# A change to a kernel

A Trainium2 kernel in raw Bass. Each change is traced through the code before it is run; then its result is given, and at the end why.

## The inputs

The reference program's inputs, by name, type and shape:

~~~text
L0_attn_x: float32 [8, 512, 128]
L0_attn_ln1_w: float32 [128]
L0_attn_Wq: float32 [128, 128]
L0_attn_Wk: float32 [128, 128]
L0_attn_Wv: float32 [128, 128]
L0_attn_rel_bias: float32 [32, 16]
L0_attn_scale: float32 [16]
L0_attn_Wo: float32 [128, 128]
L0_attn_ln2_w: float32 [128]
L0_attn_W1: float32 [128, 512]
L0_attn_W2: float32 [512, 128]
L0_ffn_router_w: float32 [8, 128]
L0_ffn_gate_w: float32 [8, 352, 128]
L0_ffn_up_w: float32 [8, 352, 128]
L0_ffn_down_w: float32 [8, 128, 352]
~~~

## The kernel

This version passes the check below. Parts that the changes do not touch are left out, as marked.

~~~python
from contextlib import ExitStack
import numpy as np
import concourse.bass as bass
from concourse import mybir
ALU = mybir.AluOpType
ACT = mybir.ActivationFunctionType
AX = mybir.AxisListType.X
F32 = mybir.dt.float32
BF16 = mybir.dt.bfloat16
I32 = mybir.dt.int32
P = 128
# ... lines 12 to 18 stand in the diff
NU = UNITS * GROUPS
LN_EPS = 1e-5
# ... lines 21 to 23 left out
PE_AT = (dict(val=1, turn0=4, turn1=8, xt=-5, qk0=-4, qk1=-2, rx=3, logits=4, vsum=1, o0=3, o1=3, yt=5, wo=6, zt=7, h0=8, h1=9, h2=10, h3=10, ffn_a=12, ffn=13, count=6, peel00=5, peel01=6, peel10=9, peel11=10),
    dict(rx=0, logits=1, vsum=0, count=3, o0=1, o1=2, yt=3, wo=5, zt=6, h0=7, h1=7, h2=7, h3=7, ffn_a=8, ffn=8))
ACT_AT = (dict(val=2, seed=1, xt=-6, qk0=-5, qk1=-2, out0=12, out1=1, rx=2, rexp=6, yt=4, ysq=12, zt=7, h0=8, h1=9, h2=10, h3=10, xb2=3, part0=4, half0=4, last0=6, part1=8, half1=9, last1=10, xar=-7, xa=1),
    dict(out1=0, rx=0, xb2=2, rexp=3, yt=4, zt=6, ysq=6, h0=6, h1=6, h2=7, h3=7, xa=3))
DVE_AT = (dict(norm0=-3, norm1=1, norm2=1, lg=2, top2=3, top2b=3, vsum=0, o0=1, o1=1, wo=4, ffn=13, astat=13, place=5, place2=6, tab0=6, tab1=6, tab2=9, ln=16, xstat=16, xb=19),
    dict(lg=1, top2=1, top2b=2, vsum=0, place=3, place2=3, tab0=4, tab1=17, tab2=21, o0=1, o1=2, wo=5, ffn=8, astat=9, ln=12, xstat=13, xb=15))
POOL_AT = (dict(far=9, yroot=11, aroot=14, xroot=19, sc0=5, sc1=10, sc2=13, sc3=17, sc4=22, sc5=22, sc6=23, sc7=23),
    dict(yroot=6, aroot=9, xroot=9, sc0=0, sc1=5, sc2=8, sc3=10, sc4=11, sc5=11, sc6=11, sc7=11))
# ... lines 32 to 38 stand in the diff
ROUTE_USES = ("rx", "logits", "count")
def bucket_starts(buckets, max_distance):
# ... lines 41 to 44 left out
    of = np.where(d < exact, d, np.minimum(big, buckets - 1))
    return [int(d[np.argmax(of >= r)]) for r in range(exact, buckets)]
def block_kernel(nc, x_d, ln1_d, wq_d, wk_d, wv_d, rel_d, scale_d, wo_d, ln2_d, w1_d, w2_d,
                 router_d, gate_d, up_d, down_d, out_d):
    NB, S, D = x_d.shape
    BUCKETS, H = rel_d.shape
    DH = D // H
    HID = w1_d.shape[1]
    E, I, _ = gate_d.shape
# ... lines 54 to 56 left out
    HC = HID // P
# ... lines 58 to 62 left out
    WEXP = 2 * I + len(IC) * P
    starts = bucket_starts(BUCKETS, 128)
    assert (S, D, DH, T, H) == (512, P, 8, 4, 16)
    UNUSED = STILES - 2 * NTOK // P
    LAST_ROW = DUMMY + (UNUSED - 1) * P
    assert UNUSED <= E
    slots_d = nc.dram_tensor("slots", [E * REGION + E * P, ROW], F32)
# ... lines 70 to 78 stand in the diff
        def sem(name):
            return ctx.enter_context(nc.semaphore(name))
# ... lines 81 to 83 left out
        arena = sb("arena", [P, WALL0 + E * WEXP])
        KS = arena[:, 0:4096].bitcast(BF16).rearrange("p (h t) -> p h t", h=H)
        QS = arena[:, 4096:8192].bitcast(BF16).rearrange("p (h t) -> p h t", h=H)
        TAB = arena[:, 8192:14336].rearrange("p (h c) -> p h c", h=H)
        V2 = [arena[:, at:at + 2048].rearrange("p (t c) -> p t c", t=T) for at in (WALL0, 14336)]
        V2F = [arena[:, at:at + 1024].rearrange("p (t c) -> p t c", t=2) for at in (WALL0 + 2048, 16384)]
        EB = [arena[:, 17408 + 1024 * u:17408 + 1024 * (u + 1)] for u in range(UNITS)]
        PP = arena[:, WALL0 + 3072:WALL0 + 4608].bitcast(BF16).rearrange("p (m c s) -> p m c s", m=2, c=3)
        QK = arena[:, WALL0 + 4608:WALL0 + 5632].rearrange("p (t c) -> p t c", t=T)
        SQ = arena[:, WALL0 + 5632:WALL0 + 6656].rearrange("p (t c) -> p t c", t=T)
        XAR = arena[:, WALL0 + 6656:WALL0 + 7168].rearrange("p (t c) -> p t c", t=T)
        XART = arena[:, WALL0 + 7168:WALL0 + 7680]
        WALL = arena[:, WALL0:WALL0 + E * WEXP]
        assert E * WEXP >= 7680
        WQKV = sb("WQKV", [P, 3 * D])
        WO = sb("WO", [P, D])
        W1 = sb("W1", [P, HID])
        W2 = sb("W2", [P, HC, D])
        RT = sb("RT", [P, E])
        LNW = sb("LNW", [P, 2])
        SCB = sb("SCB", [P, H])
        IDN = sb("IDN", [P, P])
        NIB = sb("NIB", [P, P], BF16)
        TRI = sb("TRI", [P, P])
        ONES = sb("ONES", [P, P])
# ... lines 109 to 115 left out
        XSUM = sb("XSUM", [P, NB])
# ... lines 117 to 120 left out
        YN = sb("YN", [P, T, D])
        YT = sb("YT", [P, S])
        Y = sb("Y", [P, T, D])
        VROW = sb("VROW", [1, D])
        ZT = sb("ZT", [P, S])
        H1T = sb("H1T", [P, HC, S])
# ... lines 127 to 137 left out
        XB = [XBA[:, r] for r in range(2)]
        XBT = sb("XBT", [P, S])
        R = 2 * T
# ... lines 141 to 156 left out
        NTE = sb("NTE", [P, E], I32)
        NTF = sb("NTF", [P, 4, E])
# ... lines 159 to 168 stand in the diff
        SCM = sb("SCM", [P, 2, max(FIRST, EARLY - FIRST, STILES - EARLY), E])
        XGA = sb("XGA", [P, INNER * ROW])
        YSA = sb("YSA", [P, INNER * D])
        XGB = arena[:, 8192:8192 + (RING - INNER) * ROW]
        YSB = arena[:, 8192 + (RING - INNER) * ROW:8192 + (RING - INNER) * (ROW + D)]
# ... lines 174 to 176 left out
        WST = [a[:, 512 * k:512 * (k + 1)] for a, n in ((YSA, 2), (XGA, 2), (WSX, 3)) for k in range(n)]
        NST = len(WST)
# ... lines 179 to 181 left out
        WSEL = [arena[:, 2 * I * r:2 * I * (r + 1)] for r in range(4)]
        MOE0 = 4 * 2 * I
        XGT = [arena[:, MOE0 + P * r:MOE0 + P * (r + 1)] for r in range(2)]
        SGB = [arena[:, MOE0 + 2 * P + NIC * P * r:MOE0 + 2 * P + NIC * P * (r + 1)] for r in range(2)]
# ... lines 186 to 192 stand in the diff
        x_in = [sem(f"x_in{i}") for i in range(4)]
        w_in = sem("w_in")
        rel_in = sem("rel_in")
        w2_in = sem("w2_in")
        const_rdy = sem("const_rdy")
# ... lines 198 to 206 stand in the diff
        var_rdy = sem("var_rdy")
        rseed_rdy = sem("rseed_rdy")
# ... lines 209 to 266 left out
        assert EARLY * P <= 2 * (NTOK - 2 * S) - E * (P - 1)
        assert FIRST * P <= 2 * (NTOK - 4 * S) - E * (P - 1)
        block = ctx.enter_context(nc.Block())
        x_v = x_d.rearrange("b (i p) d -> p (b i) d", p=P)
        out_v = out_d.rearrange("b (i p) d -> p (b i) d", p=P)
        N_W, N_REL, N_W2 = 5, 3, 4
# ... lines 273 to 278 stand in the diff
                          key=PE_AT[body >= NB].get)
        def use1(body, k):
            return sum(len(uses(c)) for c in range(body)) + uses(body).index(k)
        def bank1(body, k):
            return M1S[use1(body, k) % 2]
# ... lines 284 to 289 left out
        def due(v, b, n):
            c, r = divmod(NU * b + n - v, NU)
# ... lines 292 to 294 left out
        FY = [arena[:, 1024 * r:1024 * (r + 1)].rearrange("p (k t d) -> p k t d", k=2, t=T) for r in range(NB)]
        SUMS = [SC[:, 0, 0:512], SC[:, 0, 512:1024], SC[:, 1, 0:512], SC[:, 1, 512:1024], M0[:, :], OA[:, :], M1S[0][:, :], M1S[1][:, :]]
# ... lines 297 to 335 left out
        def mul_first(eng, g, u):
            e = EB[u].rearrange("p (j c) -> p j c", j=2)
            h0 = col(g, 2 * u)
            tab = TAB[:, h0:h0 + 3:2, :].rearrange("p j (a c) -> p j a c", a=3)[:, :, 0:3:2, :]
            v = e[:, :, 0:256].rearrange("p j (a c) -> p j a c", a=2)
            return eng.tensor_tensor(v, v, tab, ALU.mult)
        def mul_mid(eng, g, u):
            e = EB[2 + u].rearrange("p (j c) -> p j c", j=2)
            h0 = col(g, 2 * u)
# ... lines 345 to 347 left out
        def store(sp, b):
            if b in OUT_POOL:
                sp.wait_ge(f_out[1], OUT_POOL.index(b) + 1)
            else:
                sp.wait_ge(f_out[0], OUT_VECTOR.index(b) + 1)
# ... lines 353 to 358 left out
        def lots_at(b, n):
            u = NU * b + n
            first, second = NU * (NB - 2) + WEIGHTS_AT[0], NU * (NB - 1) + WEIGHTS_AT[1]
# ... lines 362 to 370 left out
        def _(sp):
# ... lines 372 to 374 left out
            with nc.allow_non_contiguous_dma(reason="small vectors"):
# ... lines 376 to 379 left out
                sp.dma_start(RB[:, :], rel_d.rearrange("r h -> h r")).then_inc(rel_in, 16)
                sp.dma_start(SCP[:, :], scale_d.rearrange("(h a) -> h a", a=1)).then_inc(rel_in, 16)
                sp.dma_start(NWB[:, 0:H], bass.AP(scale_d.tensor, scale_d.offset, [[0, P], [1, H]])).then_inc(rel_in, 16)
# ... lines 383 to 386 left out
                sp.dma_start(RT[:, :], router_d.rearrange("e h -> h e")).then_inc(w2_in, 16)
# ... lines 388 to 404 stand in the diff
                    sp.wait_ge(wt_full, i - NST + 1)
# ... lines 406 to 412 left out
            def stack(b):
# ... lines 414 to 421 left out
                def rows(h0, n, done):
                    at = 2 * r * 3 * P * S + h0 * S
                    sp.wait_ge(parts_out[0], 16 * (b + 1))
                    for c in range(3):
                        sp.dma_start(QS[24 * c:24 * c + 24, h0:h0 + n, :],
                                     bass.AP(parts_d, at + c * P * S, [[H * S, DH], [0, 3], [1, n * S]])
                                     ).then_inc(done, 16)
                    sp.wait_ge(parts_out[1], 16 * (b + 1))
                    for c in range(3):
                        sp.dma_start(KS[24 * c:24 * c + 24, h0:h0 + n, :],
                                     bass.AP(parts_d, at + 3 * P * S, [[H * S, DH], [P * S, 3], [1, n * S]])
                                     ).then_inc(done, 16)
                for half in range(2):
                    if b == NB - 1 and half:
                        for i in range(NHI, NHI + 4):
                            stage(i)
                    if b > 0:
                        sp.wait_ge(qk_done, NU * (b - 1) + NU // 2 * (half + 1))
# ... lines 440 to 446 stand in the diff
            sp.wait_ge(dummy_rdy, 2)
# ... lines 448 to 453 left out
            def load(s, r, it):
# ... lines 455 to 461 left out
                sp.dma_start(XG[r][:, :], slots_d.ap()[bass.ds(row, P), :]).then_inc(xg_in[r], 16)
# ... lines 463 to 466 left out
            for s in range(EARLY):
# ... lines 468 to 474 left out
                if PADS_AT <= s < PADS_AT + E:
                    row = sp.value_load(PADI[0:1, s - PADS_AT:s - PADS_AT + 1], min_val=0, max_val=DUMMY)
                    e = s - PADS_AT
                    sp.dma_start(slots_d.ap()[bass.ds(row, P), :], pads_d.ap()[P * e:P * (e + 1), :]).then_inc(pad_out, 16)
# ... lines 479 to 494 left out
        def _(pe):
# ... lines 496 to 501 left out
            def turn4(bank, src):
                for t in range(T):
                    mm = pe.transpose(bank[:, P * t:P * (t + 1)], src[:, t, :], IDN[:, :])
                return mm
            def keep_busy(n, bank=M1S[1]):
                for _ in range(n):
                    pe.matmul(bank[:, 0:2 * P], IDN[:, :], IDN[:, :].unsqueeze(1).broadcast_to([P, 2, P]), start=True, stop=True)
            def pre_xt(b):
                take0(b, 0)
                pe.wait_ge(xar_rdy, b + 1)
                turn4(M0, XAR).then_inc(m0_full, 1)
            def pre_qk(b, i):
                take0(b, 1 + i)
                if b == 0 and i == 0:
                    pe.wait_ge(wq_rdy, 1)
                for k in range(2):
                    t = 2 * i + k
                    mm = pe.matmul(M0[:, 2 * D * k:2 * D * (k + 1)], XART[:, P * t:P * (t + 1)], WQKV[:, 0:2 * D], start=True, stop=True)
                mm.then_inc(m0_full, 1)
            def pre_val(b):
                take0(b, 3)
                for t in range(T):
                    mm = pe.matmul(M0[:, D * t:D * (t + 1)], XART[:, P * t:P * (t + 1)], WQKV[:, 2 * D:3 * D], start=True, stop=True)
                mm.then_inc(m0_full, 1)
            def pre_turn(b, m):
                take0(b, 4 + m)
                pe.wait_ge(qk_norm, b + 1)
                for t in range(T):
# ... lines 530 to 542 stand in the diff
                    pe.wait_ge(nib_rdy, 1)
# ... lines 544 to 551 stand in the diff
                    pe.wait_ge(kq_first, 16 * 6)
                elif u == 0 and (g % 2 == 0 or b == 0 and g == 1):
                    pe.wait_ge(kq_in[g // 2], 16 * 6 * (b + 1))
                s = SC[:, n % 2, :]
                if u < 2:
                    for i in range(2):
                        h = HG * g + 2 * u + i
                        mm = pe.matmul(s[:, 512 * i:512 * i + 512], KS[0:ROWS, h, 0:P], QS[0:ROWS, h, :], start=True, stop=True)
                elif u < 4:
                    for i in range(2):
                        h = HG * g + 2 * (u - 2) + i
                        pe.matmul(s[:, 512 * i:512 * i + 384], KS[0:ROWS, h, P:2 * P], QS[0:ROWS, h, P:4 * P], start=True, stop=True)
                        mm = pe.matmul(s[:, 512 * i + 384:512 * i + 512], KS[0:ROWS, h, 3 * P:4 * P], QS[0:ROWS, h, 3 * P:4 * P],
                                       start=True, stop=True)
                else:
                    for i in range(4):
                        h = HG * g + i
                        mm = pe.matmul(s[:, 256 * i:256 * i + 256], KS[0:ROWS, h, 2 * P:3 * P], QS[0:ROWS, h, 2 * P:4 * P],
                                       start=True, stop=True)
                mm.then_inc(qk_done, 1)
            def pv(b, g, vals, t, q0, n, probs, first=False, last=False):
                for j in range(4):
                    h = col(g, j)
                    mm = pe.matmul(OA[32 * j:32 * j + 32, q0:q0 + n], vals[:, t, 32 * h:32 * h + 32], probs(j),
# ... lines 576 to 604 left out
            def ffn(body, tiles):
# ... lines 606 to 608 left out
                for t in tiles:
                    for c in range(HC):
                        mm = pe.matmul(M1[:, P * t:P * (t + 1)], H1T[:, c, P * t:P * (t + 1)], W2[:, c, :],
                                       start=c == 0, stop=c == HC - 1)
                return mm
            def on_m1(body, k):
# ... lines 615 to 617 left out
                if k in ("o0", "o1"):
                    pe.wait_ge(o_out, 2 * b + 2)
                    for i in range(2):
                        t = 2 * int(k[1]) + i
                        for bank in range(2):
                            mm = pe.transpose(M1[:, 256 * i + P * bank:256 * i + P * (bank + 1)],
                                              OS[:, bank, P * t:P * (t + 1)], IDN[:, :])
                elif k == "vsum":
                    mm = pe.matmul(M1[0:1, 0:P], XSUM[:, b:b + 1], WQKV[:, 2 * D:3 * D], start=True, stop=True)
                elif k == "yt":
                    pe.wait_ge(yn_rdy, b + 1)
                    mm = turn4(M1, YN)
                elif k == "wo":
# ... lines 631 to 633 left out
                    for t in range(T):
                        mm = pe.matmul(M1[:, P * t:P * (t + 1)], YT[:, P * t:P * (t + 1)], WO[:, :], start=True, stop=True)
                elif k == "zt":
                    pe.wait_ge(*drained(body, "wo"))
                    mm = turn4(M1, Y)
                elif k in ("h0", "h1", "h2", "h3"):
# ... lines 640 to 643 left out
                    mm = pe.matmul(M1[:, :], W1[:, P * c:P * (c + 1)], ZT[:, :], start=True, stop=True)
                elif k == "ffn":
                    mm = ffn(body, range(T // 2, T))
                elif k == "rx":
                    pe.wait_ge(xb_rdy, b + 1)
                    for t in range(T):
                        mm = pe.transpose(M1[:, P * t:P * (t + 1)], XB[b % 2][:, t, 0, 0:D], IDN[:, :])
                elif k == "logits":
                    pe.wait_ge(*drained(body, "rx"))
                    for t in range(T):
                        mm = pe.matmul(M1[:, E * t:E * (t + 1)], XBT[:, P * t:P * (t + 1)], RT[:, :], start=True, stop=True)
                else:
                    pe.wait_ge(route_m, b // 2 + 1)
                    pe.matmul(M1[:, 0:R * E], TRI[:, :], MM[:, :, :].rearrange("p t e -> p (t e)"), start=True, stop=False,
                              skip_group_check=True)
                    for t in range(R):
                        mm = pe.matmul(M1[:, E * (t + 1):E * (R + 1)], ONES[:, :],
                                       MM[:, t, :].unsqueeze(1).broadcast_to([P, R - t, E]), start=False, stop=t == R - 1,
                                       skip_group_check=True)
                mm.then_inc(full1(body, k)[0], 1)
            def weights(i):
# ... lines 665 to 669 left out
                for j, (kind, a, c) in enumerate(lots[i]):
                    i0, k = IC[c] if kind == "d" else (P * j, P)
                    mm = pe.transpose(M0[0:k, P * j:P * (j + 1)], WST[i % NST][:, i0:i0 + k], IDN[:, :])
                mm.then_inc(wt_full, 1)
            def xt(s, r, nload):
                pe.wait_ge(xg_in[r % RING], nload)
                pe.wait_ge(xt_rdy, s)
                pe.transpose(M0[:, 0:P], XG[r % RING][:, 0:D], IDN[:, :]).then_inc(xt_full, 1)
            def gu(s, r):
# ... lines 679 to 681 left out
                for m in range(2):
                    for c, (i0, n) in enumerate(IC):
                        mm = pe.matmul(SC[0:n, r % 2, 512 * m + P * c:512 * m + P * (c + 1)], WSEL[s % 4][:, I * m + i0:I * m + i0 + n],
                                       XGT[r % 2], start=True, stop=True)
                    mm.then_inc((gate_full, up_full)[m], 1)
            def down(s, r, off):
# ... lines 688 to 690 left out
                for c, (i0, n) in enumerate(IC):
                    mm = pe.matmul(OA[:, 0:P], HTB[r % 2][0:n, P * c:P * (c + 1)],
                                   WALL[0:n, bass.ds(off + 2 * I + P * c, P)], start=c == 0, stop=c == NIC - 1)
                mm.then_inc(y_full, 1)
# ... lines 695 to 703 left out
            def early(s):
                if s == 0:
                    pe.wait_ge(table_rdy, 1)
                    pe.wait_ge(exp_done, NU * NB)
                    pe.wait_ge(wt_free, NWT)
                    pe.wait_ge(xg_in[0], 16)
                    pe.transpose(M0[:, 0:P], XG[0][:, 0:D], IDN[:, :]).then_inc(xt_full, 1)
                if s == 1:
                    pe.wait_ge(o_out, 2 * NB)
                if s == FIRST:
# ... lines 714 to 739 stand in the diff
                for n in positions(b):
# ... lines 741 to 746 stand in the diff
                            pv23(*before)
                        if u == 2 and b < NB or n == 0 and b == NB:
# ... lines 749 to 753 left out
                    for m in range(2):
                        if 1 <= due(PRE[f"turn{m}"], b, n) < NB:
                            pre_turn(due(PRE[f"turn{m}"], b, n), m)
                        for k in range(2):
                            if 1 <= due(PRE[f"peel{m}{k}"], b, n) < NB:
                                peel(due(PRE[f"peel{m}{k}"], b, n), m, k)
                    if 2 <= due(PRE["xt"], b, n) < NB:
                        pre_xt(due(PRE["xt"], b, n))
                    for i in range(2):
                        if 2 <= due(PRE[f"qk{i}"], b, n) < NB:
                            pre_qk(due(PRE[f"qk{i}"], b, n), i)
# ... lines 765 to 777 left out
            for b in BY_TENSOR:
                pe.wait_ge(yt_in[b], 16)
                for k in range(2):
                    mm = pe.matmul(SUMS[b], IDN[:, :], FY[b][:, k, :, :].rearrange("p t d -> p (t d)"), start=k == 0, stop=k == 1)
                mm.then_inc(sum_full, 1)
        @block.scalar
        def _(act):
            def exp_unit(b, n):
                u = n % UNITS
                act.wait_ge(qk_done, NU * b + n + 1)
# ... lines 788 to 790 left out
                act.activation(EB[u], SC[:, n % 2, :], ACT.Exp).then_inc(exp_done, 1)
            def pre_copy(b, k):
                act.wait_ge(m0_full, USES0 * b + k + 1)
                if k == 0:
                    act.activation(XART[:, :], M0[:, :], ACT.Copy, accum_out=XSUM[:, b:b + 1]).then_inc(m0_free, 1)
                    return
                if k < 3:
                    if k == 1 and b >= 1:
                        act.wait_ge(ss_rdy, b)
                    ts = slice(2 * (k - 1), 2 * k)
                    act.activation(QK[:, ts, :], M0[:, :], ACT.Copy)
                    act.activation(SQ[:, ts, :], M0[:, :], ACT.Square).then_inc(m0_free, 1)
                    return
                if b == 0:
                    act.wait_ge(v2_const, 2)
                if b >= 2:
                    act.wait_ge(pv_done, 12 * (b - 1))
                v2 = V2[b % 2].rearrange("p t (n s) -> p t n s", s=64)
                v = M0[:, :].rearrange("p (t n a d) -> p t n a d", t=T, a=2, d=DH)
                act.activation(v2[:, :, :, 0:8], v[:, :, :, 0, :], ACT.Copy)
                act.activation(v2[:, :, :, 48:56], v[:, :, :, 1, :], ACT.Copy).then_inc(m0_free, 1)
            def root_seeds(b):
# ... lines 813 to 817 left out
                act.activation(RSQ[:, :], RSQ[:, :], ACT.Exp, scale=-0.5).then_inc(seed_rdy, 1)
            def x_seeds(k):
# ... lines 820 to 824 left out
                act.activation(RSR[:, :, n0:n1], RSR[:, :, n0:n1], ACT.Exp, scale=-0.5).then_inc(rseed_rdy, 1)
# ... lines 826 to 850 left out
            def out_bank(b, bank):
                act.wait_ge(pv_done, 12 * b + 6 * (bank + 1))
                if b > 0:
                    act.wait_ge(*full1(b, "o1"))
                act.activation(OS[:, bank, :], OA[:, :], ACT.Copy).then_inc(o_out, 1)
            def evac(body, k):
                act.wait_ge(*full1(body, k))
                dst, func = {"yt": (YT[:, :], ACT.Copy), "zt": (ZT[:, :], ACT.Copy),
                             "rx": (XBT[:, :], ACT.Copy)}.get(k) or (H1T[:, int(k[1]), :], ACT.Relu)
# ... lines 860 to 863 left out
            def silu(s, r):
                act.wait_ge(gate_full, s + 1)
                for k, c0, c1 in CHUNKS:
                    ins = act.activation(SGB[r % 2][0:k, c0:c1], SC[0:k, r % 2, c0:c1], ACT.Silu)
                ins.then_inc(sg_rdy, 1)
            def evac_y(s, r):
                act.wait_ge(y_full, s + 1)
                act.activation(YS[r % RING], OA[:, 0:P], ACT.Copy, scale=XG[r % RING][:, D:D + 1]).then_inc(ys_rdy, 1)
            def step(s, r):
                if s + 1 < STILES:
                    evac_x(s + 1, r + 1)
                if s < STILES:
# ... lines 876 to 885 stand in the diff
            xar(0)
# ... lines 887 to 904 stand in the diff
                for n in positions(b):
                    for i in lots_at(*divmod(NU * b + n - 1, NU)):
                        act.wait_ge(wt_full, i + 1)
                        if i == NHI:
                            act.wait_ge(pv_done, 3 * GROUPS * (NB - 1))
# ... lines 910 to 919 stand in the diff
                        pre_copy(due(PRE["val"], b, n), 3)
                    for m in range(2):
                        if 1 <= due(PRE[f"part{m}"], b, n) < NB:
                            first_part(due(PRE[f"part{m}"], b, n), m)
                        if 1 <= due(PRE[f"half{m}"], b, n) < NB:
                            second_part(due(PRE[f"half{m}"], b, n), m)
# ... lines 926 to 929 left out
                    for k, name in enumerate(("xt", "qk0", "qk1")):
                        if 2 <= due(PRE[name], b, n) < NB:
                            pre_copy(due(PRE[name], b, n), k)
# ... lines 933 to 954 left out
                    if b % 2 and b >= 3 and n == at["rexp"]:
                        act.wait_ge(route_d, (b - 1) // 2)
                        act.activation(EX[:, :, :], EX[:, :, :], ACT.Exp).then_inc(route_e, 1)
# ... lines 958 to 964 left out
            def final_seeds(q):
# ... lines 966 to 969 left out
                act.activation(y, y, ACT.Exp, scale=-0.5).then_inc(f_seed, 1)
# ... lines 971 to 989 left out
        def _(dve):
            steps = [0]
            def link(ins):
                steps[0] += 1
                ins.then_inc(dve_step, 1)
                dve.wait_ge(dve_step, steps[0])
# ... lines 996 to 1030 left out
            link(dve.tensor_scalar(RB[:, :], RB[:, :], SCP[:, 0:1], None, ALU.mult))
            dve.memset(CMW, 0.0)
            dve.memset(BR[:, 0:P + 1], NEG)
            exact = BUCKETS // 2
            dve.tensor_copy(BR[:, P + 1:P + exact], RB[:, 1:exact])
            ends = starts[1:] + [2 * P]
            for r in range(exact, BUCKETS):
                a, z = starts[r - exact], ends[r - exact]
                last = dve.tensor_copy(BR[:, P + a:P + z], RB[:, r:r + 1].broadcast_to([H, z - a]))
            link(last)
# ... lines 1041 to 1048 stand in the diff
                                       SQ[:, :, :].rearrange("p t c -> p (t c)").rearrange("p (g d h) -> p g h d", d=DH, h=H), AX, ALU.add))
                dve.tensor_scalar(SS[:, :], SS[:, :], KQ_EPS, None, ALU.add).then_inc(ss_rdy, 1)
            def norm_roots(b):
# ... lines 1052 to 1057 left out
                dve.tensor_tensor(rs[:, :, 0, :], rs[:, :, 0, :], SCB[:, :].unsqueeze(1).broadcast_to([P, T, H]), ALU.mult
                                  ).then_inc(rs_rdy, 1)
            def norm_apply(b):
                dve.wait_ge(rs_rdy, b + 1)
                rs = RSQ[:, :].rearrange("p (t m h) -> p t m h", t=T, m=2)
                for t in range(T):
                    v = QK[:, t, :].rearrange("p (m d h) -> p m d h", m=2, h=H)
                    last = dve.tensor_tensor(v, v, rs[:, t].unsqueeze(2).broadcast_to([P, 2, DH, H]), ALU.mult)
                last.then_inc(qk_norm, 1)
            def mul(b, n):
                g, u = divmod(n, UNITS)
                heads = slice(col(g, 0), col(g, 3) + 1, 2)
# ... lines 1070 to 1074 left out
                elif u == 4:
                    e = EB[4].rearrange("p (j c) -> p j c", j=4)
                    dve.tensor_tensor(e, e, TAB[:, heads, P:3 * P], ALU.mult).then_inc(mul_dve, 1)
            def post(body, k):
# ... lines 1079 to 1081 left out
                if k in ("o0", "o1"):
# ... lines 1083 to 1089 left out
                    if k == "o1":
                        dve.wait_ge(*drained(body, k))
                        dve.tensor_copy(YN[0:1, 0, :], VROW[0:1, :]).then_inc(yn_rdy, 1)
# ... lines 1093 to 1128 left out
            def second_best(b):
# ... lines 1130 to 1132 left out
                dve.tensor_tensor(EX[:, :, E], MX[:, 1, :], MX[:, 0, :], ALU.subtract).then_inc(route_d, 1)
# ... lines 1134 to 1194 left out
            def select(s):
                if s in (FIRST, EARLY):
                    dve.wait_ge(table_rdy, 2 if s == FIRST else 3)
                dve.tensor_copy(WSEL[s % 4], WALL[:, bass.ds(weights_offset(dve, s), 2 * I)]).then_inc(wsel_rdy, 1)
# ... lines 1199 to 1209 left out
            for i in range(2, 4):
                dve.wait_ge(x_in[i], 16)
# ... lines 1212 to 1228 stand in the diff
            dve.tensor_copy(TB[:, :], EROW[:, :])
            ones_at_first(0)
            PRE = DVE_AT[0]
            if PRE["norm0"] < 0:
                norm_sums(1)
# ... lines 1234 to 1242 stand in the diff
                        mul(b, n)
                    if 1 <= due(PRE["norm0"], b, n) < NB:
# ... lines 1245 to 1321 left out
            def moments(b):
                if b in BY_TENSOR:
                    dve.wait_ge(sum_full, BY_TENSOR.index(b) + 1)
                elif b in BY_POOL:
                    dve.wait_ge(f_sum, BY_POOL.index(b) + 1)
# ... lines 1327 to 1357 left out
        def _(pool):
            steps = [0]
            def link(ins):
                steps[0] += 1
                ins.then_inc(pool_step, 1)
                pool.wait_ge(pool_step, steps[0])
            pool.memset(IDN[:, :], 0.0)
# ... lines 1365 to 1368 left out
            pool.iota(EROW[:, :], pattern=[[REGION, E]], base=0, channel_multiplier=0, allow_small_or_imprecise_dtypes=True)
            pool.iota(REV[:, :, :], pattern=[[0, R], [-1, E]], base=E, channel_multiplier=0, allow_small_or_imprecise_dtypes=True)
            link(pool.iota(SIO[:, :], pattern=[[1, STILES]], base=0, channel_multiplier=0, allow_small_or_imprecise_dtypes=True))
            pool.affine_select(out=IDN[:, :], in_=IDN[:, :], compare_op=ALU.not_equal, fill=1.0, base=0,
                               pattern=[[-1, P]], channel_multiplier=1)
            pool.affine_select(out=TRI[:, :], in_=TRI[:, :], compare_op=ALU.is_gt, fill=0.0, base=0,
                               pattern=[[1, P]], channel_multiplier=-1)
            link(pool.memset(NIB[:, :], 0.0))
            pool.affine_select(out=NIB[:, :], in_=NIB[:, :], compare_op=ALU.not_equal, fill=-1.0, base=0,
# ... lines 1378 to 1383 stand in the diff
                pool.memset(v[:, :, :, 8:16], 1.0)
                pool.memset(v[:, :, :, 56:64], 1.0).then_inc(v2_const, 1)
            pool.wait_ge(v2_const, 2)
            for k, v in enumerate(PADV):
                link(pool.memset(v, 0.0))
                pool.iota(v[:, :, D + 1].bitcast(I32), pattern=[[P, E]], base=2 * NTOK + k * E * P, channel_multiplier=1
                          ).then_inc(dummy_rdy, 1)
# ... lines 1391 to 1397 stand in the diff
                    last = pool.tensor_tensor(V2F[b % 2][:, t, :].rearrange("p (h s) -> p h s", h=H),
                                              V2[b % 2][:, t, :].rearrange("p (h s) -> p h s", h=H),
                                              CF[:, :].unsqueeze(2).broadcast_to([P, H, 32]), ALU.mult)
# ... lines 1401 to 1404 left out
            def scatter(b, t):
                r = b % 2
                if t == 0:
                    pool.wait_ge(xb2_rdy, b + 1)
                    pool.wait_ge(xb_rdy, b + 1)
                    pool.iota(XB[r][:, :, :, D + 1].bitcast(I32), pattern=[[1, T], [T, 2]], base=2 * S * b,
                              channel_multiplier=2 * T).then_inc(dest_rdy, 1)
# ... lines 1412 to 1430 left out
            for b in range(NB + 2):
                at = POOL_AT[b >= NB]
                for n in positions(b):
                    g, u = divmod(n, UNITS)
                    if b < NB and (u == 3 or u == 1 and not takes(b, g)):
                        pool.wait_ge(exp_done, NU * b + n + 1)
# ... lines 1437 to 1497 left out
def kernel(**inputs):
# ... lines 1499 to 1502 left out
    for name in _INS:
        a = np.ascontiguousarray(inputs[name])
        arrays[f"in_{name}"] = a
        args.append(nc.dram_tensor(f"in_{name}", a.shape, mybir.dt.from_np(a.dtype), kind="ExternalInput").ap())
# ... lines 1507 to 1511 left out
~~~

## The check

Each version is built for the chip and then run in the instruction-level simulator with its race detector on. The run must end, and the outputs must be finite and agree with the reference within bounds. A version can fail by a data race, a semaphore race, a deadlock, NaN or inf, wrong values, a read of memory that it has not written, or a refusal by the build. The simulator fills memory that was never written with NaN and refuses most reads of bytes that still belong to an earlier tile.

## Change 1, to the kernel above

~~~diff
--- before.py
+++ after.py
@@ -12,7 +12,6 @@
 NEG = -1.0e30
 RING = 16
 INNER = 8
-COPIES = 16
 ROWS = 72
 UNITS = 5
 GROUPS = 4
@@ -32,7 +31,7 @@
 WEIGHTS_AT = (14, 3)
 FIRST = 24
 EARLY = 40
-TABLE_AT = 5
+TABLE_AT = (0, 1, 2, 3, 6, 7)
 PADS_AT = 32
 STEPS = 16
 M1_USES = ("rx", "logits", "vsum", "o0", "o1", "yt", "wo", "zt", "h0", "h1", "h2", "h3", "ffn", "count")
@@ -70,9 +69,9 @@
     pads_d = nc.dram_tensor("pads", [E * P, ROW], F32)
     ytok_d = nc.dram_tensor("ytok", [2 * NTOK + 2 * E * P, D], F32)
     parts_d = nc.dram_tensor("parts", [2, 2, 3, P, S], BF16)
-    PITCH = 3 * P + COPIES + 1
-    toe_d = nc.dram_tensor("toe", [H, COPIES, PITCH], F32)
-    cfar_d = nc.dram_tensor("cfar", [H, 1], F32)
+    toe_d = nc.dram_tensor("toe", [H, 3 * P], F32)
+    TW = 2 * P + 3 * P // 4
+    assert starts[-1] <= P
     with ExitStack() as ctx:
         def sb(name, shape, dt=F32):
             return ctx.enter_context(nc.sbuf_tensor(name, shape, dt))
@@ -159,10 +158,13 @@
         SIO = sb("SIO", [P, STILES])
         SRF = sb("SRF", [P, 2, STILES])
         SRI = sb("SRI", [P, 2, STILES], I32)
-        rows = EB[UNITS - 1][0:H, :]
-        BR, CMR, RB = rows[:, 0:3 * P], rows[:, 3 * P:4 * P], rows[:, 4 * P:4 * P + BUCKETS]
-        CMW = EB[UNITS - 1][:, 3 * P:4 * P]
-        GM, SCP = rows[:, 5 * P:5 * P + 1], rows[:, 5 * P + 1:5 * P + 2]
+        yw, ynw = (a[:, :, :].rearrange("p a b -> p (a b)") for a in (Y, YN))
+        BR, CMR, RB = yw[0:H, 0:3 * P], yw[0:H, 3 * P:4 * P], ynw[0:H, 0:BUCKETS]
+        CMW = yw[:, 3 * P:4 * P]
+        GM, SCP = ynw[0:H, P:P + 1], ynw[0:H, P + 1:P + 2]
+        h1w = H1T[:, :, :].rearrange("p a b -> p (a b)")
+        TOE = h1w[:, 0:4 * TW].rearrange("p (h x) -> p h x", h=4)
+        FLIP = h1w[:, 4 * TW:4 * TW + P]
         CF = sb("CF", [P, H])
         WRAW = OS[:, :, :].rearrange("p a b -> p (a b)")[:, 0:3 * D]
         W1R = OS[:, :, :].rearrange("p a b -> p (a b)")[:, 3 * D:3 * D + HID]
@@ -186,7 +188,6 @@
         HTB = [arena[:, MOE0 + 2 * P + NIC * P * (2 + r):MOE0 + 2 * P + NIC * P * (3 + r)] for r in range(2)]
         assert MOE0 + 2 * P + 4 * NIC * P <= 8192
         SC = ctx.enter_context(nc.psum_tensor("SC", [P, 2, 1024], F32))
-        CMB = SC[:, :, :].rearrange("p a b -> p (a b)").rearrange("p (h c) -> p h c", h=H)
         OA = ctx.enter_context(nc.psum_tensor("OA", [P, 512], F32))
         M0 = ctx.enter_context(nc.psum_tensor("M0", [P, 512], F32))
         M1S = [ctx.enter_context(nc.psum_tensor(f"M1{r}", [P, 512], F32)) for r in range(2)]
@@ -198,9 +199,10 @@
         wq_rdy = sem("wq_rdy")
         bias_rows = sem("bias_rows")
         bias_dram = sem("bias_dram")
-        bias_in = [sem("bias_in0"), sem("bias_in1")]
-        cm_full = sem("cm_full")
-        tab_raw = sem("tab_raw")
+        bias_in = sem("bias_in")
+        flip_rdy = sem("flip_rdy")
+        cf_full, cf_rdy = sem("cf_full"), sem("cf_rdy")
+        tab_full = sem("tab_full")
         tab_exp = sem("tab_exp")
         tab_rdy = sem("tab_rdy")
         v2_const = sem("v2_const")
@@ -273,6 +275,17 @@
         HX = NT // 4
         HG = H // GROUPS
         USES0 = 6
+        TABS = H * 3 * P // 512
+        TAB_BANKS = [SC[:, k // 2, 512 * (k % 2):512 * (k % 2 + 1)] for k in range(4)] + [M1S[k % 2][:, :] for k in range(TABS - 4)]
+        TABF = arena[:, 8192:8192 + H * 3 * P]
+        def table_parts(k):
+            at, parts = 512 * k, []
+            while at < 512 * (k + 1):
+                h, c = divmod(at, 3 * P)
+                n = min(P if c < P else 3 * P - c, 512 * (k + 1) - at)
+                parts.append((h, c, n, at - 512 * k))
+                at += n
+            return parts
         def uses(body):
             return sorted((k for k in M1_USES if (body % 2 and 3 <= body <= NB + 1 if k == "count" else
                                                   2 <= body <= NB + 1 if k in ROUTE_USES else 1 <= body <= NB)),
@@ -388,17 +401,11 @@
                 sp.dma_start(WO[:, :], wo_d).then_inc(w2_in, 16)
             sp.wait_ge(bias_rows, 1)
             with nc.allow_non_contiguous_dma(reason="broadcasts"):
-                sp.dma_start(toe_d.ap()[:, :, 0:3 * P], BR.unsqueeze(1).broadcast_to([H, COPIES, 3 * P])).then_inc(bias_dram, 16)
-                sp.dma_start(cfar_d.ap(), BR[:, 3 * P - 1:3 * P]).then_inc(bias_dram, 16)
-                sp.wait_ge(bias_dram, 32)
-                sp.dma_start(CF[:, :], bass.AP(cfar_d, 0, [[0, P], [1, H]])).then_inc(bias_in[0], 16)
-            def load_bias(half):
-                h0 = H // 2 * half
-                for k in range(0, P, COPIES):
-                    sp.dma_start(TAB[k:k + COPIES, h0:h0 + H // 2, P:3 * P],
-                                 bass.AP(toe_d, P - k + h0 * PITCH * COPIES, [[PITCH - 1, COPIES], [PITCH * COPIES, H // 2], [1, 2 * P]])
-                                 ).then_inc(bias_in[half], 16)
-            load_bias(0)
+                sp.dma_start(toe_d.ap(), BR).then_inc(bias_dram, 16)
+                sp.wait_ge(bias_dram, 16)
+                for i in range(4):
+                    sp.dma_start(TOE[32 * i:32 * i + 32, :, :],
+                                 bass.AP(toe_d, 4 * i * 3 * P + 1, [[1, 32], [3 * P, 4], [1, TW]])).then_inc(bias_in, 16)
             wrows = [w.rearrange("e i h -> (e i) h").rearrange("(n p) h -> p n h", p=P) for w in (gate_d, up_d)]
             def stage(i):
                 if i >= NST:
@@ -440,7 +447,6 @@
                     if b == 0 and half == 0:
                         rows(0, HG, kq_first)
                         rows(HG, HG, kq_in[0])
-                        load_bias(1)
                     else:
                         rows(2 * HG * half, 2 * HG, kq_in[half])
             stack(0)
@@ -530,13 +536,30 @@
                     mm = pe.matmul(M0[:, P * t:P * (t + 1)], QK[:, t, D * m:D * (m + 1)], IDN[:, :], is_transpose=True,
                                    start=t == 0, stop=True, skip_group_check=True)
                 mm.then_inc(m0_full, 1)
-            def spread_cm(h0, h1):
-                if h0 == 0:
-                    pe.wait_ge(bias_rows, 1)
-                for h in range(h0, h1):
-                    mm = pe.matmul(CMB[:, h, :], IDN[:, h:h + 1].broadcast_to([P, P]), CMW, start=True, stop=True)
-                if h1 == H:
-                    mm.then_inc(cm_full, 1)
+            def far_bias():
+                pe.wait_ge(bias_rows, 1)
+                pe.matmul(OA[:, 0:H], BR[:, 3 * P - 1:3 * P].broadcast_to([H, P]), IDN[0:H, 0:H], start=True, stop=True).then_inc(cf_full, 1)
+            def table_max(k):
+                first = True
+                for h, c, n, at in table_parts(k):
+                    if c < P:
+                        for j in range(4):
+                            pe.matmul(TAB_BANKS[k][32 * j:32 * j + 32, at:at + n], IDN[:, h:h + 1].broadcast_to([P, 32]), CMW,
+                                      start=first, stop=False, skip_group_check=True)
+                        first = False
+            def table_rows(k, i):
+                if k == 0 and i == 0:
+                    pe.wait_ge(flip_rdy, 1)
+                    pe.wait_ge(bias_in, 64)
+                parts = table_parts(k)
+                h, c, n, at = parts[i]
+                x = c if c < P else c - P
+                for j in range(4):
+                    mm = pe.matmul(TAB_BANKS[k][32 * j:32 * j + 32, at:at + n], FLIP[:, 32 * (h // 4):32 * (h // 4) + 32],
+                                   TOE[:, h % 4, 96 - 32 * j + x:96 - 32 * j + x + n],
+                                   start=False, stop=i == len(parts) - 1, skip_group_check=True)
+                if i == len(parts) - 1:
+                    mm.then_inc(tab_full, 1)
             def peel(b, m, k):
                 pe.wait_ge((part1_rdy, part2_rdy)[k], 2 * b + m + 1)
                 if b == 0 and m == 0 and k == 0:
@@ -544,8 +567,8 @@
                 pe.matmul(M0[:, :], NIB[:, :], PP[:, m, k, :], start=False, stop=True, skip_group_check=True).then_inc(rest_full, 1)
             def scores(b, n):
                 g, u = divmod(n, UNITS)
-                if NU * b + n == 0:
-                    pe.wait_ge(tab_raw, 1)
+                if b == 0 and n < 2:
+                    pe.wait_ge(tab_exp, 2 * n + 2)
                 if NU * b + n >= 2:
                     pe.wait_ge(exp_done, NU * b + n - 1)
                 if b == 0 and n == 0:
@@ -714,26 +737,41 @@
                     pe.wait_ge(table_rdy, 2)
                 step(s, s % RING, s // RING)
             pe.wait_ge(const_rdy, 1)
-            keep_busy(9)
+            keep_busy(9, OA)
             pre_xt(0)
-            keep_busy(2)
+            keep_busy(2, OA)
             for i in range(2):
                 pre_qk(0, i)
-                keep_busy(2)
+                keep_busy(2, OA)
             pre_val(0)
-            keep_busy(10)
-            for m in range(2):
-                pre_turn(0, m)
-                spread_cm(6 * m, 6 * m + 2)
-                for k in range(2):
-                    peel(0, m, k)
-                    spread_cm(6 * m + 2 * k + 2, 6 * m + 2 * k + 4)
-            spread_cm(12, H)
+            keep_busy(9, OA)
+            far_bias()
+            pre_turn(0, 0)
+            for k in range(0, 3):
+                table_max(k)
+            peel(0, 0, 0)
+            for k in range(3, 6):
+                table_max(k)
+            peel(0, 0, 1)
+            table_rows(0, 0)
+            table_rows(0, 1)
+            pre_turn(0, 1)
+            table_rows(0, 2)
+            table_rows(1, 0)
+            peel(0, 1, 0)
+            table_rows(1, 1)
+            table_rows(1, 2)
+            peel(0, 1, 1)
+            for k in (2, 3):
+                for i in range(3):
+                    table_rows(k, i)
             pre_xt(1)
-            for i in range(2):
-                keep_busy(2)
-                pre_qk(1, i)
-            keep_busy(2)
+            for i in range(3):
+                table_rows(4, i)
+            pre_qk(1, 0)
+            for i in range(3):
+                table_rows(5, i)
+            pre_qk(1, 1)
             PRE = PE_AT[0]
             for b in range(NB + 2):
                 at = PE_AT[b >= NB]
@@ -741,6 +779,12 @@
                     g, u = divmod(n, UNITS)
                     if b < NB:
                         scores(b, n)
+                    if b == 0 and n in TABLE_AT:
+                        k = TABS // 2 + TABLE_AT.index(n)
+                        pe.wait_ge(tab_exp, k - 1)
+                        table_max(k)
+                        for i in range(3):
+                            table_rows(k, i)
                     before = (b, g - 1) if g else (b - 1, GROUPS - 1)
                     if 0 <= before[0] < NB and (b < NB or before[0] == NB - 1 and b == NB and g == 0):
                         if u == 1 and b < NB or n == 0 and b == NB:
@@ -876,10 +920,9 @@
                     silu(s, r)
                 if s >= 1:
                     evac_y(s - 1, r - 1)
-            def exp_table(half):
-                act.wait_ge(tab_raw, half + 1)
-                tab = TAB[:, H // 2 * half:H // 2 * (half + 1), :]
-                act.activation(tab, tab, ACT.Exp).then_inc(tab_exp, 1)
+            def exp_table(k):
+                act.wait_ge(tab_full, k + 1)
+                act.activation(TABF[:, 512 * k:512 * (k + 1)], TAB_BANKS[k], ACT.Exp).then_inc(tab_exp, 1)
             PRE = ACT_AT[0]
             act.preload_act_table_set("natural_log_exp_and_others")
             x_seeds(0)
@@ -887,18 +930,22 @@
             for k in range(4):
                 pre_copy(0, k)
             root_seeds(0)
+            act.wait_ge(cf_full, 1)
+            act.activation(CF[:, :], OA[:, 0:H], ACT.Exp).then_inc(cf_rdy, 1)
             for m in range(2):
                 first_part(0, m)
                 if m == 1:
                     x_seeds(1)
                 second_part(0, m)
                 third_part(0, m)
-            act.wait_ge(bias_in[0], 16 * (P // COPIES + 1))
-            act.activation(CF[:, :], CF[:, :], ACT.Exp).then_inc(tab_exp, 1)
             xar(1)
-            for k in range(2):
-                pre_copy(1, k)
-            exp_table(0)
+            for k in range(3):
+                exp_table(k)
+            pre_copy(1, 0)
+            exp_table(3)
+            exp_table(4)
+            pre_copy(1, 1)
+            exp_table(5)
             pre_copy(1, 2)
             for b in range(NB + 2):
                 at = ACT_AT[b >= NB]
@@ -910,10 +957,10 @@
                             for m in range(2):
                                 act.wait_ge(parts_out[m], 16 * NB)
                         copy_lot(act.copy, i)
-                    if b == 0 and n == TABLE_AT + 1:
-                        exp_table(1)
                     if b < NB:
                         exp_unit(b, n)
+                    if b == 0 and n in TABLE_AT:
+                        exp_table(TABS // 2 + TABLE_AT.index(n))
                     if 1 <= due(PRE["seed"], b, n) < NB:
                         root_seeds(due(PRE["seed"], b, n))
                     if 1 <= due(PRE["val"], b, n) < NB:
@@ -1041,8 +1088,8 @@
             link(dve.tensor_reduce(GM[:, :], BR[:, P + 1:3 * P], AX, ALU.max))
             link(dve.tensor_scalar(BR[:, P + 1:3 * P], BR[:, P + 1:3 * P], GM[:, 0:1], None, ALU.subtract))
             dve.memset(CMR[:, 0:1], 0.0)
-            dve.tensor_tensor_scan(CMR[:, 1:P], BR[:, P + 1:2 * P], BR[:, P + 1:2 * P], NEG, ALU.max, ALU.max
-                                   ).then_inc(bias_rows, 1)
+            link(dve.tensor_tensor_scan(CMR[:, 1:P], BR[:, P + 1:2 * P], BR[:, P + 1:2 * P], NEG, ALU.max, ALU.max))
+            dve.tensor_scalar(CMR, CMR, -1.0, None, ALU.mult).then_inc(bias_rows, 1)
             def norm_sums(b):
                 dve.wait_ge(m0_free, USES0 * b + 3)
                 link(dve.tensor_reduce(SS[:, :].rearrange("p (g h) -> p g h", h=H),
@@ -1212,17 +1259,10 @@
                 x_moments(HX * i, HX * (i + 1))
             x_variances(T, NT)
             x_roots(1, T, NT)
-            def raw_table(half, cm):
-                heads = slice(H // 2 * half, H // 2 * (half + 1))
-                dve.wait_ge(bias_in[half], 16 * (P // COPIES + 1 - half))
-                dve.tensor_tensor(TAB[:, heads, 0:P], TAB[:, heads, P:2 * P], cm[:, heads, 0:P], ALU.subtract).then_inc(tab_raw, 1)
             def ones_at_first(half):
-                dve.wait_ge(tab_exp, half + 2)
+                dve.wait_ge(tab_exp, TABS // 2 * (half + 1))
                 dve.memset(TAB[0:1, H // 2 * half:H // 2 * (half + 1), 0:1], 1.0).then_inc(tab_rdy, 1)
                 dve.wait_ge(tab_rdy, half + 1)
-            dve.wait_ge(cm_full, 1)
-            link(dve.tensor_copy(TAB[:, H // 2:H, 0:P], CMB[:, H // 2:H, :]))
-            raw_table(0, CMB)
             dve.wait_ge(w2_in, 16 * N_W2)
             dve.tensor_scalar(W1[:, :], W1R, LNW[:, 1:2], None, ALU.mult).then_inc(wq_rdy, 1)
             dve.wait_ge(const_rdy, 1)
@@ -1234,9 +1274,7 @@
             for b in range(NB + 2):
                 at = DVE_AT[b >= NB]
                 for n in positions(b):
-                    if b == 0 and n == TABLE_AT:
-                        raw_table(1, TAB)
-                    if b == 0 and n == TABLE_AT + 3:
+                    if b == 0 and n == TABLE_AT[-1] + 2:
                         ones_at_first(1)
                     if b < NB and (n % UNITS in (0, 2, 4) or n % UNITS == 1 and takes(b, n // UNITS)):
                         dve.wait_ge(exp_done, NU * b + n + 1)
@@ -1378,6 +1416,10 @@
                                pattern=[[-1, P]], channel_multiplier=1).then_inc(nib_rdy, 1)
             pool.wait_ge(nib_rdy, 1)
             pool.memset(IDLE[:, :], 0.0).then_inc(const_rdy, 1)
+            link(pool.memset(FLIP, 0.0))
+            pool.affine_select(out=FLIP.rearrange("p (i m) -> p i m", m=32), in_=FLIP.rearrange("p (i m) -> p i m", m=32),
+                               compare_op=ALU.not_equal, fill=1.0, base=-31, pattern=[[-32, 4], [1, 32]], channel_multiplier=1
+                               ).then_inc(flip_rdy, 1)
             for r in range(2):
                 link(pool.memset(V2[r][:, :, :], 0.0))
                 v = V2[r].rearrange("p t (n s) -> p t n s", s=64)
@@ -1391,7 +1433,7 @@
             def far_values(b):
                 pool.wait_ge(m0_free, USES0 * b + 4)
                 if b == 0:
-                    pool.wait_ge(tab_exp, 1)
+                    pool.wait_ge(cf_rdy, 1)
                 if b >= 2:
                     pool.wait_ge(pv_done, 12 * (b - 1))
                 for t in range(2):
~~~

### Trace

1. The hunks, in order.
- Constants: `COPIES` goes, and `TABLE_AT` becomes (0,1,2,3,6,7).
- DRAM: `toe_d` becomes [16,384] and `cfar_d` goes. `TW`=256+96=352.
- SBUF: BR, CMR and CMW move into Y. RB, GM and SCP move into YN. TOE and FLIP sit in H1T.
- PSUM and semaphores: `CMB` goes. `bias_in` is now single. New: `flip_rdy`, `cf_full`, `cf_rdy`, `tab_full`.
- Helpers: `TABS`=12, `TAB_BANKS`, `TABF`, `table_parts`.
- SP: one store of BR, four TOE loads, both `load_bias` calls removed.
- PE: `far_bias`, `table_max`, `table_rows`, changed waits in `scores`, new prologue and loop work, and `keep_busy` on OA.
- ACT: `exp_table(k)` and the CF exponential.
- DVE: CMR is negated, `raw_table` goes, and the `ones_at_first` thresholds change.
- Pool: FLIP is built, and `far_values` waits `cf_rdy`.

2. Does everything fit? `W1R` sits in OS after 384 words, and h0..h3 give HC=4, so H1T has 2048 words. TOE takes 1408 and FLIP 128, ending at 1536. Y and YN have 512 words each. CMR ends at 512 and SCP at 130. SC, OA, M0 and two M1 make 8 banks, as before. No allocation grows.

3. What does `table_parts` return?
- k=0: (h0,c0,n128,at0), (h0,c128,n256,at128), (h1,c0,n128,at384).
- k=1: (h1,128,256,0), (h2,0,128,256), (h2,128,128,384).
- k=2: (h2,256,128,0), (h3,0,128,128), (h3,128,256,256).
- k=3 starts at word 1536 = 4·384, so the pattern repeats.

Every k has three parts, so `range(3)` is exact, and k=11 ends at 6144, the end of TAB.

4. DRAM and TOE bounds. `sp.dma_start(toe_d.ap(), BR)` follows `sp.wait_ge(bias_rows, 1)`. The four reads follow `sp.wait_ge(bias_dram, 16)`. The last read index is 4608+1+31+1152+351=6143, inside 6144. All 128 partitions and all 352 columns of TOE are written. The wait on 64 is the full total of four DMAs, so partial completions cannot satisfy it.

5. Are the values the old ones? The old load gave TAB[p,h,128+c]=BR[h,128-p+c]. FLIP is one where -31+p-32i+m=0, that is p=32i+31-m. TOE[32i+q,hh,x]=toe[4i+hh,1+q+x]. With q=31-m and offset 96-32j+x, the index is 128-(32j+m)+x, the same element. The largest read ends at 96+256=352, or at 96+128+128=352 for c=256: exactly TW. The other TOE rows are finite (-1e30 at worst) and meet zeros. A masked entry exponentiates to 0.

6. The cumulative maximum. `IDN[:, h:h+1].broadcast_to([P, 32])` selects row h of CMW. CMW is zeroed on all partitions before CMR is filled, so no NaN enters. CMR is now negated, and the sum is BR-cm as before. The scan is linked before the in-place negation. The memset of column 0 precedes the scan on the same FIFO engine, so the linked wait covers it as well. `bias_rows` moves to the negation, so DMA and PE see final bytes.

7. Do the PSUM bits add correctly? In each bank the first c<128 part uses `start=first` for all four j. By the Trainium skill's PSUM page, that clears the bank on each written 32-partition quadrant. In k=0 the second maximum (at 384) finds clear bits and overwrites. `table_rows` with start=False adds on the maximum's columns and overwrites the others. k=1 has one maximum part, and its start still clears the whole bank. Nothing else writes these banks before the rows: `peel` and `pre_*` use M0. The shown `keep_busy` calls now use OA. Any call in left-out lines that names no bank would default to M1S[1]; none is printed inside the window.

8. `stop` is true only on the last part. The groups use `skip_group_check=True`, and the `count` use has the same shape, with its first columns never covered by the stopping matmul. Completion is signalled by `mm.then_inc(tab_full, 1)` on the last matmul. PE matmuls complete in program order, so ACT waiting k+1 sees the whole bank.

9. Operand rules. Outputs start at partitions 0/32/64/96 with M=32, the geometry `pv` uses, and the column tiles touch disjoint quadrants. `far_bias` has K=16 on both operands, giving OA[:,h]=BR[h,383]. ACT reads PSUM fp32 and writes SBUF. Pool touches SBUF only.

10. Bank reuse.
- Tables 0,1 fill SC[:,0] and tables 2,3 fill SC[:,1]. `pe.wait_ge(tab_exp, 2 * n + 2)` asks 2 before unit 0 and 4 before unit 1: each half has been read.
- For k=6, M1S[0] was last read by exponential 4, and the wait is 5. For k=7 the wait is 6.
- k=8 waits 7, met after exponential 6 at ACT's n=0. k=10 waits 9 and k=11 waits 10, met by n=3.

No PE write can meet an ACT read of the same bank.

11. Can the prologue deadlock? ACT runs tables 0,1,2, pre_copy(1,0), 3, 4, pre_copy(1,1), 5, pre_copy(1,2). PE runs tables 0..3, pre_xt(1), 4, pre_qk(1,0), 5, pre_qk(1,1). pre_copy(1,0) needs only pre_xt(1). pre_qk(1,0) follows table 4, and ACT's exponentials 3 and 4 do not depend on it. `flip_rdy` comes right after `const_rdy`. `bias_in` needs only DVE's rows and SP. DVE's wait for six exponentials precedes norm_sums(1), and none of the six needs it; the `ss_rdy` value 1 came from batch 0. No cycle.

12. Can the loop deadlock? At n=6 PE has waited exp_done 5 and tab_exp 9, then issues table 10 before the previous group's `pv`. ACT may need that `pv` before unit 6, but PE does not wait for exponential 10 there. At n=7, exp_done 6 and tab_exp 10 are already possible. DVE waits for 12 at n=9, after mul(0,8), and group 2 starts at n=10. The two heads slices show even or odd heads within each half, so groups 0 and 1 use heads 0..7, covered by tables 0..5 and threshold 6.

13. OA and CF. ACT reads OA after `cf_full`. The next OA writer is `pv`, after PE waits on tab_exp and exp_done, which later instructions on ACT's FIFO raise. `far_values` waits `cf_rdy`, whose sole increment follows the write.

14. Are the borrowed buffers free? In the printed lines H1T, Y and YN are first used in body 1, after PE has waited exp_done 19, and the last table (n=7) is finished by then. M1's first use is also in body 1. Setup lines that might use Y, YN or H1T as scratch are left out; no printed line does. Moving RB and BR out of EB[4] removes a dependency.

15. Weighing. No fault is found in indices, bits, thresholds or cycles. The riskiest new access is the reuse of M1S and SC as table banks under running attention. It is closed by `pe.wait_ge(tab_exp, k - 1)` and `pe.wait_ge(tab_exp, 2 * n + 2)`. The remaining risk lies in unseen early uses of H1T/Y/YN or an unseen `keep_busy`. The forecast is a pass.

Verdict before the run: it passes the check (chance of passing: 84 in 100).

### Result

The version passed the check. It also gave the right result on a Trainium2 chip.

## Why change 1 passed

A near version failed with a data race:

~~~text
RaceCondition: Single-core race (core 0)
READ(H1T) without proper synchronization with prior op WRITE(H1T) that updates bias_in1 to 16, but this READ only waited on bias_in1 >= 0. The prior op is SDMA packets on HWDGE queue of SP (qSPDynamicHW) engines 0,1,2,3,4,5,6,7,8,9,10,11,12,13,14,15 (#19 on engine 0).
Prior Instruction I-73 :  SP DMACopy out=[dt.float32@H1T_set+131072:[[2048, 32], [352, 4], [1, 352]]] in=[dt.float32@toe_set+3073:[[1, 32], [384, 4], [1, 352]]] queue=qSPDynamicHW mode=Copy oob_is_err=True cce_op=AluOpType.bypass single_packet=False ant_dge_precooked=True  update:S[bias_in1]+=16
[cut]
~~~

From that version to this one (the hunks that bear on the fault; 3 others are left out):

~~~diff
--- before.py
+++ after.py
@@ -200,5 +200,5 @@
         bias_rows = sem("bias_rows")
         bias_dram = sem("bias_dram")
-        bias_in = [sem("bias_in0"), sem("bias_in1")]
+        bias_in = sem("bias_in")
         flip_rdy = sem("flip_rdy")
         cf_full, cf_rdy = sem("cf_full"), sem("cf_rdy")
@@ -406,5 +406,5 @@
                 for i in range(4):
                     sp.dma_start(TOE[32 * i:32 * i + 32, :, :],
-                                 bass.AP(toe_d, 4 * i * 3 * P + 1, [[1, 32], [3 * P, 4], [1, TW]])).then_inc(bias_in[i // 2], 16)
+                                 bass.AP(toe_d, 4 * i * 3 * P + 1, [[1, 32], [3 * P, 4], [1, TW]])).then_inc(bias_in, 16)
             wrows = [w.rearrange("e i h -> (e i) h").rearrange("(n p) h -> p n h", p=P) for w in (gate_d, up_d)]
             def stage(i):
@@ -549,8 +549,7 @@
                         first = False
             def table_rows(k, i):
-                if k % 6 == 0 and i == 0:
-                    if k == 0:
-                        pe.wait_ge(flip_rdy, 1)
-                    pe.wait_ge(bias_in[k // 6], 32)
+                if k == 0 and i == 0:
+                    pe.wait_ge(flip_rdy, 1)
+                    pe.wait_ge(bias_in, 64)
                 parts = table_parts(k)
                 h, c, n, at = parts[i]
~~~

The easiest thing to get wrong is how much of TOE one table matmul reads. `table_rows` takes `TOE[:, h % 4, ...]` on all 128 partitions. `FLIP[:, 32 * (h // 4):32 * (h // 4) + 32]` only zeroes the rows of the other head groups; they are still read. So even k=0, which covers heads 0 and 1, needs all four loads. This version increments one semaphore by 16 per load and waits `pe.wait_ge(bias_in, 64)` before the first row matmul. 64 is the full sum, so early completions of some loads cannot meet it.

The near version used `bias_in[i // 2]` and waited 32 on `bias_in[k // 6]`, so tables 0 to 5 waited only for i=0 and 1. The message names the unwaited write: 131072 is 64·2048, partition 64, and 3073 is 8·384+1, so it is load i=2 on `bias_in1`. The reader is not named; by the code it is likely the first `table_rows` matmul on PE.

The deciding rule comes from the code and the message: a zero weight does not remove a read, and every partition of the operand must be ordered. The Trainium skill's DMA page adds that only the full count means all data has landed.

The trace in hindsight. The forecast was right. Step 4 decided it, with 64 as "the full total of four DMAs", together with step 5, "The other TOE rows are finite" and "meet zeros", which sees the whole-operand read. Step 15 ranks bank reuse as the riskiest access; the near run shows that the TOE wait was a close risk too.
False: step 12, "after mul(0,8)". Unit 8 has u=3, which the DVE gate `n % UNITS in (0, 2, 4)` or 1 excludes; DVE's last unit before n=9 is 7. The ordering conclusion stands.
Step 12's head ranges rest on the left-out `col`. Steps 7 and 14 rest on left-out lines for unseen `keep_busy` calls and scratch uses. The pass settles those doubts for the check, and the chip gave the right result.

To carry over. When a load is split over several DMAs and a matmul selects a part by zero weights, check that its wait covers every DMA that fills any partition of the operand, not only the ones whose values survive.
